# A change to a kernel

A Trainium2 kernel in Tile for eight cores. Each change is traced through the code before it is run; then its result is given, and at the end why.

## The inputs

From the reference program:

~~~python
kernel_name = 'mk_decoder_preln_d1_seqx_r8_3c7f6a'
~~~

The reference program's inputs, by name, type and shape, before any split over the cores:

~~~text
x: bfloat16 [64, 128, 128]
ctx_1024: bfloat16 [64, 77, 128]
L0_attn_Wq: bfloat16 [128, 128]
L0_attn_bq: bfloat16 [128]
L0_attn_Wk: bfloat16 [128, 128]
L0_attn_bk: bfloat16 [128]
L0_attn_Wv: bfloat16 [128, 128]
L0_attn_bv: bfloat16 [128]
L0_attn_Wo: bfloat16 [128, 128]
L0_attn_bo: bfloat16 [128]
L0_xattn_Wq: bfloat16 [16, 128, 8]
L0_xattn_bq: bfloat16 [16, 8]
L0_xattn_Wk: bfloat16 [16, 128, 8]
L0_xattn_bk: bfloat16 [16, 8]
L0_xattn_Wv: bfloat16 [16, 128, 8]
L0_xattn_bv: bfloat16 [16, 8]
L0_xattn_Wo: bfloat16 [128, 128]
L0_xattn_bo: bfloat16 [128]
L0_ffn_router_w: bfloat16 [128, 8]
L0_ffn_up_w: bfloat16 [7, 128, 512]
L0_ffn_gate_w: bfloat16 [7, 128, 512]
L0_ffn_down_w: bfloat16 [7, 512, 128]
L0_ffn_shared_up_w: bfloat16 [128, 512]
L0_ffn_shared_gate_w: bfloat16 [128, 512]
L0_ffn_shared_down_w: bfloat16 [512, 128]
~~~

## The kernel

This version passes the check below. Parts that the changes do not touch are left out, as marked.

~~~python
import numpy as np
import ml_dtypes
import concourse.bass as bass
from concourse import mybir
from concourse.libnrt import get_dma_mask_from_physical, logical_to_physical_core_id, PhysicalAddress
BF = mybir.dt.bfloat16
F32 = mybir.dt.float32
I32 = mybir.dt.int32
U16 = mybir.dt.uint16
ACT = mybir.ActivationFunctionType
OP = mybir.AluOpType
AX = mybir.AxisListType
PSUM = bass.MemoryType.PSUM
ALL = ("core_a", "core_b", "hbm")
NB, S, D, H, DH, T = 8, 128, 128, 16, 8, 77
NE, HID = 8, 512
RW = 132
NOV = 7
SCALE = DH ** -0.5
SHIFT = 32.0
BOUND2 = ((74.0 + SHIFT) / SCALE) ** 2
def input_shard_spec():
    return {"x": (ALL, None, None), "ctx_1024": (ALL, None, None)}
def _consts():
# ... lines 25 to 41 left out
    rows = [1024 * e8, 8 - e8,
            np.tile(128 * (s7 + 1), (7, 1)).ravel(),
# ... lines 44 to 47 left out
    cr = np.concatenate([np.tile(row, (128, 1)), p[:, None] + 128.0 * e8[None, :]], 1).astype(np.float32)
    ci = np.tile(np.arange(1024, dtype=np.float16), (128, 1))
    return cb, cf, cr, ci
def kernel(tc, ins, outs):
# ... lines 52 to 54 left out
    NR = cr_np.shape[1]
# ... lines 56 to 59 left out
    disp = nc.dram_tensor("disp", [NE * 1024, RW], U16)
    from contextlib import ExitStack
    with ExitStack() as es:
        cp = es.enter_context(tc.tile_pool(name="const", bufs=1))
        wk = es.enter_context(tc.tile_pool(name="work", bufs=2))
        x_sb = cp.tile([128, NB, D], BF, name="x_sb")
        xr = ins["x"][:, :, :].rearrange("b s d -> s b d")
        cb = cp.tile([128, 512], BF, name="cb")
        cf = cp.tile([128, 260], F32, name="cf")
        wq = cp.tile([128, 4, 128], BF, name="wq")
        brow = cp.tile([1, 8, 128], BF, name="brow")
        ctx_sb = cp.tile([T, NB, D], BF, name="ctx_sb")
        xw = cp.tile([128, 4, 128], BF, name="xw")
        rw = cp.tile([128, NE], BF, name="rw")
        upw = cp.tile([128, NE, HID], BF, name="upw")
        gtw = cp.tile([128, NE, HID], BF, name="gtw")
        dnw = cp.tile([128, NE, 4, D], BF, name="dnw")
        def row(eng, i, ap):
            eng.dma_start(brow[:, i], ap.rearrange("(o d) -> o d", o=1))
        crow = cp.tile([128, 2, 128], BF, name="crow")
        rrow = cp.tile([128, 4, 128], BF, name="rrow")
        nc.vector.memset(rrow[:], 0.0)
        ones256 = cp.tile([128, 256], BF, name="ones256")
# ... lines 83 to 107 left out
        cr = cp.tile([128, NR], F32, name="cr")
        nc.sync.dma_start(cr[:], cr_d[:, :])
        zz = cp.tile([128, 14 * RW], U16, name="zz")
# ... lines 111 to 120 left out
        ci = cp.tile([128, 1024], mybir.dt.float16, name="ci")
# ... lines 122 to 128 left out
        wT = cp.tile([128, 6, 128], BF, name="wT")
        bcol = cp.tile([128, 8], F32, name="bcol")
        bcb = cp.tile([128, 6], BF, name="bcb")
        x1 = cp.tile([128, NB, D], F32, name="x1")
        x2 = cp.tile([128, NB, D], F32, name="x2")
        yT = cp.tile([128, 3, NB * S], BF, name="yT")
        vm = cp.tile([128, NB, H, 9], BF, name="vm")
        kT = cp.tile([128, NB * S], BF, name="kT")
        qbd = cp.tile([128, 2, 4, NB * S], BF, name="qbd")
        ctxT = cp.tile([128, NB * T], BF, name="ctxT")
        kxT = cp.tile([128, NB * T], BF, name="kxT")
        vx = cp.tile([T, NB, H, 9], BF, name="vx")
        rls = cp.tile([128, 8, 2, H], F32, name="rls")
        warm = cp.tile([128, 128], BF, name="warm")
        nc.vector.memset(warm[:], 0.0)
        gb = cp.tile([128, 8], F32, name="gb")
        kxm = cp.tile([128, 1], F32, name="kxm")
        half = cp.tile([128, 2], F32, name="half")
        nc.gpsimd.memset(half[:], -0.5)
        eps = cp.tile([128, 1], F32, name="eps")
# ... lines 149 to 151 left out
        stage = cp.tile([128, 8, NB * D], BF, name="stage")
        with tc.tile_pool(name="pt", bufs=1, space=PSUM) as pt, tc.tile_pool(name="spool", bufs=2, space=PSUM) as spool, \
                tc.tile_pool(name="opool", bufs=1, space=PSUM) as opool, tc.tile_pool(name="fpool", bufs=1, space=PSUM) as fpool, tc.tile_pool(name="ppool", bufs=8) as ppool, tc.tile_pool(name="hp", bufs=6) as hp:
            one11 = ones256[0:1, 0:1]
            def bias_cols(ps, lo, idx):
                for i, bi in enumerate(idx):
                    nc.tensor.matmul(ps[:, lo + i:lo + i + 1], brow[:, bi], one11, start=True, stop=True)
            def wprep_qk():
                wps = pt.tile([128, 512], F32, name="wps", tag="pa")
                nc.tensor.matmul(wps[:, 0:256], wq[:, 0], rot2, start=True, stop=True)
                nc.tensor.matmul(wps[:, 256:512], wq[:, 1], rot2, start=True, stop=True)
                fill(4)
                nc.scalar.copy(wT[:, 0:2].rearrange("p a b -> p (a b)"), wps[:, 0:256])
                nc.vector.tensor_copy(wT[:, 2:4].rearrange("p a b -> p (a b)"), wps[:, 256:512])
                b_ = rrow[0:1, 2:4].rearrange("p w (h z d) -> p (w h) z d", z=2, d=4)
                r_ = rrow[0:1, 0:2].rearrange("p w (h z d) -> p (w h) z d", z=2, d=4)
                nc.gpsimd.tensor_scalar(r_[:, :, 0], b_[:, :, 1], -1.0, 1.0, op0=OP.mult, op1=OP.mult)
                nc.gpsimd.tensor_copy(r_[:, :, 1], b_[:, :, 0])
            fpt = [fpool.tile([128, 512], F32, name="fp", tag="fp")]
            wtile = fpt[0][:, 384:512]
            def fill(n):
                for i in range(n):
                    nc.tensor.matmul(wtile, warm[:], warm[:], start=True, stop=True)
            def wprep_vo():
                wps = pt.tile([128, 512], F32, name="wps2", tag="pa")
                nc.tensor.matmul(wps[:, 0:128], wq[:, 2], ident, start=True, stop=True)
                nc.tensor.matmul(wps[:, 128:256], wq[:, 3], ident, start=True, stop=True)
                nc.scalar.copy(wT[:, 4:6].rearrange("p a b -> p (a b)"), wps[:, 0:256])
            def wprep_x1():
                bps = pt.tile([128, 512], F32, name="bps2", tag="pa")
                bias_cols(bps, 0, [4, 2, 6])
                late.append(lambda: nc.scalar.copy(bcol[:, 4:5], bps[:, 0:1]))
                late.append(lambda: nc.scalar.copy(bcb[:, 4:6], bps[:, 1:3]))
            def wprep_x2():
                bps = pt.tile([128, 512], F32, name="bps3", tag="pa")
                nc.tensor.matmul(bps[0:1, 0:128], bcb[:, 4:5], wT[:, 5], start=True, stop=True)
                nc.tensor.matmul(bps[0:1, 128:256], bcb[:, 5:6], xw[:, 3], start=True, stop=True)
                late.append(lambda: nc.scalar.copy(crow[0:1].rearrange("p a b -> p (a b)"), bps[0:1, 0:256]))
            def ln_stats(src, ps, fin=True):
                n = 2 * len(ps)
                mv = wk.tile([128, 6, 2], F32, name="mv", bufs=6)
                st = wk.tile([128, 6, 6], F32, name="st", bufs=4)
                for i in range(n):
                    nc.vector.bn_stats(st[:, i], src[:, 2 * ps[0] + i])
                for i in range(n):
                    nc.vector.bn_aggr(mv[:, i], st[:, i])
                rstd = wk.tile([128, 6], F32, name="rstd", bufs=6)
                if fin:
                    ln_rstd(mv, rstd, n)
                return mv, rstd
            def ln_parts(src, p):
                mv = wk.tile([128, 6, 2], F32, name="mv", bufs=6)
                st = wk.tile([128, 6, 6], F32, name="st", bufs=4)
                rstd = wk.tile([128, 6], F32, name="rstd", bufs=6)
                nc.vector.bn_stats(st[:, 0], src[:, 2 * p])
                return [lambda: nc.vector.bn_stats(st[:, 1], src[:, 2 * p + 1]), lambda: nc.vector.bn_aggr(mv[:, 0], st[:, 0]),
                        lambda: nc.vector.bn_aggr(mv[:, 1], st[:, 1])], (mv, rstd)
            def ln_rstd(mv, rstd, n=2):
                lv = wk.tile([128, 6], F32, name="lv", bufs=4)
                nc.scalar.activation(lv[:, 0:n], mv[:, 0:n, 1], ACT.Ln, bias=eps[:])
                nc.scalar.activation(rstd[:, 0:n], lv[:, 0:n], ACT.Exp, scale=-0.5)
            def ln_rstd_pool(mv, rstd):
                ve = wk.tile([128, 2], F32, name="ve", bufs=4)
                nc.gpsimd.tensor_scalar(ve[:], mv[:, 0:2, 1], 1e-5, 1.0, op0=OP.add, op1=OP.mult)
                nc.gpsimd.tensor_tensor(rstd[:, 0:2], ve[:], half[:], op=OP.pow)
            def ln_y(src, p, mv, rstd, o, eng, y=None):
                if y is None:
                    y = wk.tile([128, 2, D], BF, name="y", bufs=4)
                if eng == "pool":
                    nm = wk.tile([128, 2], F32, name="nm", bufs=4)
                    nc.gpsimd.tensor_scalar(nm[:], mv[:, o:o + 2, 0], -1.0, 1.0, op0=OP.mult, op1=OP.mult)
                for i in range(2):
                    if eng == "pool":
                        nc.gpsimd.tensor_scalar(y[:, i], src[:, 2 * p + i], nm[:, i:i + 1], rstd[:, o + i:o + i + 1], op0=OP.add, op1=OP.mult)
                    else:
                        nc.vector.tensor_scalar(y[:, i], src[:, 2 * p + i], mv[:, o + i, 0:1], rstd[:, o + i:o + i + 1], op0=OP.subtract, op1=OP.mult)
                return y
            def ln_tp(y, eng):
                tp = pt.tile([128, 512], BF, name="tp", tag="pa" if eng == "act" else "pd")
                for i in range(2):
                    nc.tensor.transpose(tp[:, i * 128:(i + 1) * 128], y[:, i, 0:D], ident)
                return tp
            late = []
            def flush():
                for f in late:
                    f()
                del late[:]
            def ln_t(y, p, ph, eng):
                tp = ln_tp(y, eng)
                dst = yT[:, ph, p * 256:(p + 1) * 256]
                if eng == "act":
                    late.append(lambda: nc.scalar.copy(dst, tp[:, 0:256]))
                else:
                    nc.vector.tensor_copy(dst, tp[:, 0:256])
            def masks(ph, p, qr, hv, npool=0):
                for j in range(4):
                    qo = qbd[:, ph, j, p * 256:(p + 1) * 256]
                    if j < npool:
                        nc.gpsimd.tensor_scalar(qo, qr[:], hv[:, j:j + 1], 1.0, op0=OP.mult, op1=OP.mult)
                    else:
                        nc.vector.tensor_scalar(qo, qr[:], hv[:, j:j + 1], None, op0=OP.mult)
            def square(sq, src, eng):
                eng.tensor_tensor(sq, src, src, op=OP.mult)
            def guard(ph, p, qr, sq, npool=0, between=()):
                n = 2 - ph
                np_ = pt.tile([128, n, 256], F32, name="n2", tag="pd")
                nc.tensor.matmul(np_[:].rearrange("p a q -> p (a q)"), blk, sq[:, 0:n].rearrange("p a q -> p (a q)"), start=True, stop=True)
                mq = wk.tile([128, 2], F32, name="mq", bufs=3)
                nc.vector.tensor_reduce(mq[:, 0:n], np_[:], axis=AX.X, op=OP.max)
                fs = list(between)
                if fs:
                    fs.pop(0)()
                g_ = gb[:, 4 * ph + p:4 * ph + p + 1]
                nc.vector.tensor_tensor(g_, mq[:, 0:1], kxm[:] if ph else mq[:, 1:2], op=OP.mult)
                if fs:
                    fs.pop(0)()
                hv = wk.tile([128, 4], F32, name="hv", bufs=3)
                nc.vector.scalar_tensor_tensor(hv[:], g_.to_broadcast([128, 4]), BOUND2, hm, op0=OP.is_le, op1=OP.mult)
                if fs:
                    fs.pop(0)()
                masks(ph, p, qr, hv, npool)
            def proj(p, w, tag="pd"):
                ps = slice(p * 256, (p + 1) * 256)
                qp = pt.tile([128, 2, 256], F32, name="qp", tag=tag)
                for z in range(2):
                    nc.tensor.matmul(qp[:, z], rrow[:, w if z else 2 + w], ones256[:], start=True, stop=False)
                    nc.tensor.matmul(qp[:, z], wT[:, 2 * w + z], yT[:, 0, ps], start=False, stop=True)
                return qp
            def rope(p, w, qp, dst):
                tt = wk.tile([128, 2, 256], BF, name="tt", bufs=4)
                nc.vector.tensor_tensor(tt[:].rearrange("p z (b s) -> p z b s", b=2), qp[:].rearrange("p z (b s) -> p z b s", b=2),
                                        csT.unsqueeze(2).to_broadcast([128, 2, 2, 128]), op=OP.mult)
                nc.vector.tensor_tensor(dst, tt[:, 0], tt[:, 1], op=OP.add)
            def query(p):
                return wk.tile([128, 256], BF, name="qr", bufs=4), wk.tile([128, 2, 256], BF, name="sq", bufs=4)
            def keys(p):
                return kT[:, p * 256:(p + 1) * 256]
            def prep_v(p):
                vp = pt.tile([128, 2, 128], F32, name="vp", tag="pa")
                for i in range(2):
                    nc.tensor.matmul(vp[:, i], yT[:, 0, (2 * p + i) * 128:(2 * p + i + 1) * 128], wT[:, 4], start=True, stop=True)
                late.append(lambda: nc.scalar.copy(vm[:, 2 * p:2 * p + 2, :, 0:8].rearrange("p b h d -> p (b h) d"), vp[:].rearrange("p b (h d) -> p (b h) d", h=H)))
            def xproj(p, qr):
                qp = pt.tile([128, 256], F32, name="xqp", tag="pd")
                nc.tensor.matmul(qp[:], xw[:, 0], yT[:, 1, p * 256:(p + 1) * 256], start=True, stop=True)
                nc.vector.tensor_scalar(qr[:], qp[:], bcol[:, 4:5], None, op0=OP.add)
            def ctx_s():
                prep["sqk"] = wk.tile([128, NB * T], BF, name="sqk", bufs=1)
                prep["mk"] = wk.tile([128, 2], F32, name="mk", bufs=1)
                square(prep["sqk"][:], kxT[:], nc.vector)
            def ctx_n(g):
                np_ = pt.tile([128, 512], F32, name="n2k", tag="pd")
                nc.tensor.matmul(np_[:, 0:4 * T], blk, prep["sqk"][:, g * 4 * T:(g + 1) * 4 * T], start=True, stop=True)
                mk = prep["mk"]
                nc.vector.tensor_reduce(mk[:, g:g + 1], np_[:, 0:4 * T], axis=AX.X, op=OP.max)
                if g == 1:
                    nc.vector.tensor_tensor(kxm[:], mk[:, 0:1], mk[:, 1:2], op=OP.max)
            def ctx_t():
                tp = pt.tile([128, 640], BF, name="ctp", tag="pa")
                for b in range(NB):
                    nc.tensor.transpose(tp[:, b * 80:b * 80 + T], ctx_sb[:, b], ident[0:T, 0:T])
                late.append(lambda: nc.scalar.copy(ctxT[:].rearrange("p (b t) -> p b t", b=8), tp[:].rearrange("p (b t) -> p b t", b=8)[:, :, 0:T]))
            def ctx_k(g):
                n4 = 4 * T
                kp = pt.tile([128, 512], F32, name="ckp", tag="pa")
                if g == 0:
                    bias_cols(kp, 400, [5])
                nc.tensor.matmul(kp[:, 0:n4], xw[:, 1], ctxT[:, g * n4:(g + 1) * n4], start=True, stop=True)
                if g == 0:
                    late.append(lambda: nc.scalar.copy(bcol[:, 5:6], kp[:, 400:401]))
                late.append(lambda: nc.scalar.activation(kxT[:, g * n4:(g + 1) * n4], kp[:, 0:n4], ACT.Identity, bias=bcol[:, 5:6]))
            def ctx_v(g):
                vp = pt.tile([128, 4, 128], F32, name="cvp", tag="pa")
                for b in range(4):
                    nc.tensor.matmul(vp[0:T, b], ctxT[:, (4 * g + b) * T:(4 * g + b + 1) * T], xw[:, 2], start=True, stop=True)
                late.append(lambda: nc.scalar.copy(vx[:, 4 * g:4 * g + 4, :, 0:8].rearrange("p b h d -> p (b h) d"), vp[0:T].rearrange("p b (h d) -> p (b h) d", h=H)))
            cfg = [(kT, vm, 128, x_sb, x1), (kxT, vx, T, x1, x2)]
            pbs, sps, fps = {}, {}, {}
            def score(t, k):
                ph, p = divmod(t, 4)
                kt, nk = cfg[ph][0], cfg[ph][2]
                b = 2 * p + k // 2
                sp = sps[t, k] = spool.tile([128, 2, 4, 128], F32, name="sp", tag="sp")
                for gg in range(2):
                    g = 2 * (k % 2) + gg
                    nc.tensor.matmul(sp[0:nk, gg], kt[32 * g:32 * g + 32, b * nk:(b + 1) * nk],
                                     qbd[32 * g:32 * g + 32, ph, :, b * 128:(b + 1) * 128], start=True, stop=True)
            def expo(t, k):
                ph, p = divmod(t, 4)
                nk = cfg[ph][2]
                if k % 2 == 0:
                    pbs[t, k // 2] = ppool.tile([128, H, 128], BF, name="pb")
                sp = sps.pop((t, k))
                pq = pbs[t, k // 2][0:nk, 8 * (k % 2):8 * (k % 2) + 8]
                nc.scalar.activation(pq.rearrange("p h q -> p (h q)"), sp[0:nk].rearrange("p a h q -> p (a h q)"), ACT.Exp, scale=SCALE, bias=-SHIFT)
                if ph == 0:
                    nc.gpsimd.affine_select(pq, pq, pattern=[[0, 8], [1, 128]], compare_op=OP.is_ge, fill=0.0, base=0, channel_multiplier=-1)
            def av(t, bi):
                ph, p = divmod(t, 4)
                vt, nk = cfg[ph][1:3]
                if bi == 0:
                    fps[t, 0] = opool.tile([128, 2, H, 9], F32, name="ol", tag="ol")
                pb = pbs.pop((t, bi))
                for h in range(H):
                    nc.tensor.matmul(fps[t, 0][:, bi, h], pb[0:nk, h], vt[:, 2 * p + bi, h], start=True, stop=True)
            def norm(t):
                ol = fps.pop((t, 0))
                rl = rls[:, t]
                nc.vector.reciprocal(rl, ol[:, :, :, 8])
                on = fps[t, 1] = wk.tile([128, 2, H, 8], BF, name="on", bufs=3)
                nc.vector.tensor_tensor(on[:], ol[:, :, :, 0:8], rl.unsqueeze(3).to_broadcast([128, 2, H, 8]), op=OP.mult)
            def otr(t, act=False):
                on = fps.pop((t, 1))
                fp = fps[t, 2] = fpt[0]
                tp = fp[:, 0:128].bitcast(BF)
                for bi in range(2):
                    nc.tensor.transpose(tp[:, bi * 128:(bi + 1) * 128], on[:, bi].rearrange("p h d -> p (h d)"), ident)
                oT = fps[t, 3] = wk.tile([128, 256], BF, name="oT", bufs=3)
                (nc.scalar.copy if act else nc.vector.tensor_copy)(oT[:], tp[:, 0:256])
            def wout(t):
                ph, p = divmod(t, 4)
                fp, oT = fps.pop((t, 2)), fps.pop((t, 3))
                wo = wT[:, 5] if ph == 0 else xw[:, 3]
                res, dst = cfg[ph][3:]
                yp = fp[:, 128:384].rearrange("p (b d) -> p b d", b=2)
                for bi in range(2):
                    nc.tensor.matmul(yp[:, bi], ones_r, crow[:, ph], start=True, stop=False)
                    nc.tensor.matmul(yp[:, bi], oT[:, bi * 128:(bi + 1) * 128], wo, start=False, stop=True)
                nc.vector.tensor_tensor(dst[:, 2 * p:2 * p + 2], yp, res[:, 2 * p:2 * p + 2], op=OP.add)
            oh = cp.tile([128, NB, NE], BF, name="oh")
            yext = []
            for p in range(4):
                ye_ = cp.tile([128, 2, RW], BF, name=f"yext{p}")
                yext.append(ye_)
            scat = []
            def router(p, tag="pd"):
                lp = pt.tile([128, 2, 2, NE], F32, name="lp", tag=tag)
                mx, m2, sm, pr = [wk.tile([128, 2], F32, name=n) for n in ("mx", "m2", "sm", "pr")]
                lm, ex, rr, ps = [wk.tile([128, 2, NE], F32, name=n) for n in ("lm", "ex", "rr", "ps")]
                sl = wk.tile([128, 2], I32, name="sl")
                ohp = oh[:, 2 * p:2 * p + 2]
                pos = lp[:, 1]
                wide = lambda v: v[:].unsqueeze(2).to_broadcast([128, 2, NE])
                def r0():
                    for i in range(2):
                        b = 2 * p + i
                        nc.tensor.matmul(lp[:, 0, i], yT[:, 2, b * 128:(b + 1) * 128], rw[:], start=True, stop=True)
                    nc.vector.tensor_reduce(mx[:], lp[:, 0], axis=AX.X, op=OP.max)
                def r1():
                    nc.vector.tensor_tensor(lm[:], lp[:, 0], wide(mx), op=OP.subtract)
                    nc.scalar.activation(ex[:], lm[:], ACT.Exp)
                def r2():
                    nc.vector.scalar_tensor_tensor(rr[:], lm[:], 0.0, c_ramp.unsqueeze(1).to_broadcast([128, 2, NE]), op0=OP.is_ge, op1=OP.mult)
                def r3():
                    nc.vector.tensor_reduce(m2[:], rr[:], axis=AX.X, op=OP.max)
                def r4():
                    nc.vector.tensor_tensor(ohp, rr[:], wide(m2), op=OP.is_equal)
                    nc.tensor.matmul(pos.rearrange("p i e -> p (i e)"), tri, ohp.rearrange("p i e -> p (i e)"), start=True, stop=False, skip_group_check=True)
                    for j in range(2 * p):
                        nc.tensor.matmul(pos, ones_r, oh[:, j:j + 1].to_broadcast([128, 2, NE]), start=False, stop=False, skip_group_check=True)
                    nc.tensor.matmul(pos[:, 1], ones_r, oh[:, 2 * p], start=False, stop=True, skip_group_check=True)
                def e3():
                    nc.vector.tensor_reduce(sm[:], ex[:], axis=AX.X, op=OP.add)
                def e4():
                    nc.vector.reciprocal(pr[:], sm[:])
                def e5():
                    nc.vector.tensor_single_scalar(yext[p][:].bitcast(F32)[:, :, 64], pr[:], 2.0, op=OP.mult)
                def p0():
                    nc.vector.tensor_tensor(ps[:], pos, c_reg.unsqueeze(1).to_broadcast([128, 2, NE]), op=OP.add)
                def p1():
                    nc.vector.tensor_tensor(ps[:], ps[:], ohp, op=OP.mult)
                def p2():
                    with nc.allow_low_precision("row indices below 8192 are exact"):
                        nc.vector.tensor_reduce(sl[:], ps[:], axis=AX.X, op=OP.add)
                def sc():
                    for i in range(2):
                        ins_ = nc.gpsimd.indirect_dma_start(out=disp[:, :], out_offset=bass.IndirectOffsetOnAxis(ap=sl[:, i:i + 1], axis=0),
                                                            in_=yext[p][:, i].bitcast(U16), in_offset=None)
                        for prev in scat:
                            tc.declare_no_dep(ins_.ins, prev.ins, reason="the rows of distinct tokens are distinct")
                        scat.append(ins_)
                return [r0, r1, r2, r3, r4, e3, p0, e4, p1, e5, p2, sc]
            def run(fs):
                for f in fs:
                    f()
            hs = {}
            def hidden_mm(g, c):
                gs = slice(g * 512, (g + 1) * 512)
                gu = spool.tile([128, 2, 512], F32, name="gu", tag="sp")
                nc.tensor.matmul(gu[:, 0], gtw[:, 7, c * 128:(c + 1) * 128], yT[:, 2, gs], start=True, stop=True)
                nc.tensor.matmul(gu[:, 1], upw[:, 7, c * 128:(c + 1) * 128], yT[:, 2, gs], start=True, stop=True)
                sg = hp.tile([128, 512], BF, name="sg")
                nc.scalar.activation(sg[:], gu[:, 0], ACT.Silu)
                hs[g, c] = gu, sg
            def hidden_hd(g, c):
                gu, sg = hs[g, c]
                hd = hs[g, c] = hp.tile([128, 512], BF, name="hd", bufs=10)
                nc.vector.tensor_tensor(hd[:], gu[:, 1], sg[:], op=OP.mult)
            def residual(q):
                xb = hs[q] = hp.tile([128, 2, 128], BF, name="xb", bufs=4)
                nc.gpsimd.tensor_copy(xb[:], x2[:, 2 * q:2 * q + 2])
            def down(g):
                a = hs["acc", g] = fpool.tile([128, 4, 128], F32, name="acc1", tag="fp") if g else opool.tile([128, 4, 128], F32, name="acc0", tag="ol")
                for i in range(4):
                    o = 256 * (i // 2) + i % 2
                    for c in range(4):
                        nc.tensor.matmul(a[:, i], hs[g, c][:, o:o + 255:2], dnw[:, 7, c], start=(c == 0 and i == 0), stop=False, skip_group_check=True)
                for q in (2 * g, 2 * g + 1):
                    for bi in range(2):
                        for j in range(2):
                            nc.tensor.matmul(a[64 * bi:64 * bi + 64, (q % 2) * 2 + j], ident[:, j:128:2], hs[q][:, bi], start=False, stop=False, skip_group_check=True)
            def check():
                rf = rls[:].rearrange("p t b h -> p (t b h)")
                ok = cp.tile([128, 264], BF, name="ok")
                okp = cp.tile([128, 1], BF, name="okp")
                def c0():
                    nc.vector.tensor_single_scalar(ok[:, 256:264], gb[:], BOUND2, op=OP.is_le)
                    nc.vector.tensor_single_scalar(ok[:, 0:256], rf, 1e-36, op=OP.is_ge)
                def c1():
                    nc.vector.scalar_tensor_tensor(ok[:, 0:256], rf, 1e30, ok[:, 0:256], op0=OP.is_le, op1=OP.mult)
                def c2():
                    nc.vector.tensor_reduce(okp[:], ok[:], axis=AX.X, op=OP.min)
                def c3():
                    okn = pt.tile([1, 1], F32, name="okn", tag="pd")
                    nc.tensor.matmul(okn[:], okp[:], ones256[:, 0:1], start=True, stop=True)
                    nc.vector.tensor_copy(flag[:], okn[:])
                return [c0, c1, c2, c3]
            flag = cp.tile([1, 1], I32, name="flag")
            def plan(between=()):
                fs = list(between)
                def gap():
                    if fs:
                        fs.pop(0)()
                tot = pt.tile([128, NE], F32, name="tot", tag="pd")
                for i in range(NB):
                    nc.tensor.matmul(tot[:], ones_r, oh[:, i], start=(i == 0), stop=(i == NB - 1))
                sc = wk.tile([1, 8, 64], F32, name="sc", bufs=1)
                NT = sc[:, 1, 0:7]
                nc.vector.tensor_tensor(sc[:, 0, 0:49].rearrange("o (e k) -> o e k", k=7), tot[0:1, 0:7].unsqueeze(2).to_broadcast([1, 7, 7]),
                                        c_thr[0:1].rearrange("o (e k) -> o e k", k=7), op=OP.is_gt)
                nc.vector.tensor_reduce(NT, sc[:, 0, 0:49].rearrange("o (e k) -> o e k", k=7), axis=AX.X, op=OP.add)
                gap()
                nc.vector.tensor_tensor(sc[:, 2, 0:42].rearrange("o (e f) -> o e f", f=7), NT.unsqueeze(1).to_broadcast([1, 6, 7]),
                                        c_le[0:1].rearrange("o (e f) -> o e f", f=7), op=OP.mult)
                nc.vector.tensor_reduce(sc[:, 3, 0:6], sc[:, 2, 0:42].rearrange("o (e f) -> o e f", f=7), axis=AX.X, op=OP.add)
                gap()
                ind = sc[:, 4, 0:42].rearrange("o (s e) -> o s e", e=6)
                nc.vector.tensor_tensor(ind, sc[:, 3, 0:6].unsqueeze(1).to_broadcast([1, 7, 6]), c_s[0:1].rearrange("o (s e) -> o s e", e=6), op=OP.is_le)
                nc.vector.tensor_reduce(sc[:, 5, 0:7], ind, axis=AX.X, op=OP.add)
                gap()
                nc.vector.tensor_tensor(sc[:, 6, 0:42].rearrange("o (s e) -> o s e", e=6), ind, NT[:, 0:6].unsqueeze(1).to_broadcast([1, 7, 6]), op=OP.mult)
                nc.vector.tensor_reduce(sc[:, 7, 0:7], sc[:, 6, 0:42].rearrange("o (s e) -> o s e", e=6), axis=AX.X, op=OP.add)
                gap()
                dyn = wk.tile([1, 2, 8], I32, name="dyn", bufs=1)
                nc.vector.tensor_single_scalar(dyn[:, 0, 0:7], sc[:, 5, 0:7], 512.0, op=OP.mult)
                nc.vector.scalar_tensor_tensor(sc[:, 7, 8:15], sc[:, 7, 0:7], -128.0, c_row[0:1], op0=OP.mult, op1=OP.add)
                nc.vector.scalar_tensor_tensor(dyn[:, 1, 0:7], sc[:, 5, 0:7], 1024.0, sc[:, 7, 8:15], op0=OP.mult, op1=OP.add)
                while fs:
                    gap()
                return dyn
            def slow_scores(t, bi):
                ph, p = divmod(t, 4)
                kt, nk = cfg[ph][0], cfg[ph][2]
                b = 2 * p + bi
                pb = pbs[t, bi] = ppool.tile([128, H, 128], BF, name="pb")
                for g in range(4):
                    sp = spool.tile([128, 2, 4, 128], F32, name="sp", tag="sp")
                    for j in range(4):
                        nc.tensor.matmul(sp[:, 0, j, 0:nk], qbd[32 * g:32 * g + 32, ph, j, b * 128:(b + 1) * 128],
                                         kt[32 * g:32 * g + 32, b * nk:(b + 1) * nk], start=True, stop=True)
                    ss = wk.tile([128, 4, 128], F32, name="ss")
                    nc.vector.tensor_copy(ss[:, :, 0:nk], sp[:, 0, :, 0:nk])
                    if ph == 0:
                        nc.gpsimd.affine_select(ss[:], ss[:], pattern=[[0, 4], [-1, 128]], compare_op=OP.is_ge, fill=-3.0e38, base=0, channel_multiplier=1)
                    smx = wk.tile([128, 4], F32, name="smx")
                    nc.vector.tensor_reduce(smx[:], ss[:, :, 0:nk], axis=AX.X, op=OP.max)
                    nc.vector.tensor_tensor(ss[:, :, 0:nk], ss[:, :, 0:nk], smx[:].unsqueeze(2).to_broadcast([128, 4, nk]), op=OP.subtract)
                    pn = wk.tile([128, 4, 128], BF, name="pn")
                    nc.scalar.activation(pn[:, :, 0:nk], ss[:, :, 0:nk], ACT.Exp, scale=SCALE)
                    tq = spool.tile([128, 2, 4, 128], F32, name="sp", tag="sp")
# ... lines 532 to 535 left out
            def slow():
                for i in range(4):
                    nc.sync.dma_start(disp[i * 1792:(i + 1) * 1792, :].rearrange("(p j) c -> p (j c)", p=128), zz[:])
                del scat[:]
                hs.clear()
                fpt[0] = fpool.tile([128, 512], F32, name="fp", tag="fp")
                for t in range(8):
                    ph, p = divmod(t, 4)
                    qr, _ = query(p)
                    if ph == 0:
                        rope(p, 0, proj(p, 0), qr[:])
                    else:
                        mv, rs = ln_stats(x1, [p])
                        ln_t(ln_y(x1, p, mv, rs, 0, "dve"), p, 1, "dve")
# ... lines 550 to 557 left out
                for p in range(4):
                    mv, rs = ln_stats(x2, [p])
                    ln_y(x2, p, mv, rs, 0, "dve", yext[p][:, :, 0:D])
                    ln_t(yext[p], p, 2, "dve")
                    run(router(p))
            E_ = mybir.EngineType
            with tc.manual_schedule(engines={E_.PE, E_.Activation, E_.DVE, E_.Pool}):
                lnx, prep, ys = {}, {}, {}
                def prep_q(p, act=False):
                    qp = proj(p, 0)
                    prep[p] = qr, sq = query(p)
                    if act:
                        nc.scalar.square(sq[:, 0], qp[:, 0])
                    rope(p, 0, qp, qr[:])
                    if not act:
                        square(sq[:, 0], qr[:], nc.vector)
                def prep_k(p, act=False):
                    kp = proj(p, 1, "pa" if act else "pd")
                    if act:
                        nc.scalar.square(prep[p][1][:, 1], kp[:, 0])
                    rope(p, 1, kp, keys(p))
                    if not act:
                        square(prep[p][1][:, 1], keys(p), nc.vector)
                fill(26)
                mv0, rs0 = ln_stats(x_sb, [0])
                wprep_qk()
# ... lines 584 to 586 left out
                mv3, rs3 = ln_stats(x_sb, [1, 2, 3])
                fill(4)
                prep_q(0, True)
                prep_k(0, True)
# ... lines 591 to 600 left out
                FILL = [2, 2, 2, 2, 0, 0, 0, 0]
                side = {(0, 0): lambda: ln_t(ys.pop(2), 2, 0, "act"), (0, 1): lambda: prep_v(1), (0, 2): lambda: ln_t(ys.pop(3), 3, 0, "act"),
                        (0, 3): wprep_x1, (1, 0): wprep_x2, (1, 1): ctx_t, (1, 2): lambda: ctx_k(0), (1, 3): lambda: ctx_k(1),
                        (2, 0): lambda: prep_v(2), (2, 2): lambda: ctx_v(0), (2, 3): lambda: ctx_v(1), (3, 0): lambda: prep_v(3)}
                prepare = {(0, 0): lambda: prep_k(1), (0, 1): lambda: guard(0, 1, *prep[1]), (0, 2): lambda: prep_q(2), (0, 3): lambda: prep_k(2),
                           (1, 0): lambda: guard(0, 2, *prep[2]), (1, 2): lambda: prep_q(3), (1, 3): lambda: prep_k(3), (2, 0): lambda: guard(0, 3, *prep[3]),
                           (2, 1): ctx_s, (2, 2): lambda: ctx_n(0), (2, 3): lambda: ctx_n(1)}
                def beat(t, k):
                    expo(t, k)
                    flush()
                    if (t, k) != (7, 3):
                        score(*divmod(4 * t + k + 1, 4))
                def extra(t, k):
                    for d in (side, prepare):
                        if (t, k) in d:
                            d[t, k]()
                for t in range(8):
# ... lines 618 to 622 left out
                    if t >= 2:
                        wout(t - 2)
                        src, q = (x1, t - 2) if t < 6 else (x2, t - 6)
                        if t < 3 or t == 7:
                            lnx[t - 2] = ln_stats(src, [q], False)
                        else:
                            between, lnx[t - 2] = ln_parts(src, q)
                    extra(t, 0)
                    beat(t, 1)
                    if 3 <= t < 7:
                        guard(1, t - 3, *prep[t + 1], between=between)
                    if t > 0:
                        av(t - 1, 0)
                    extra(t, 1)
                    if t == 7:
                        r0 = router(0)
                        run(r0[0:2])
                    fill(FILL[t])
                    beat(t, 2)
                    if t >= 2:
                        (ln_rstd if t < 5 or t == 7 else ln_rstd_pool)(*lnx[t - 2])
                        ys[t - 2] = ln_y(src, q, lnx[t - 2][0], lnx[t - 2][1], 0, "pool",
                                         yext[q][:, :, 0:D] if t >= 6 else None)
                    if t == 7:
                        run(r0[2:])
                    if t > 0:
                        av(t - 1, 1)
                        norm(t - 1)
                    extra(t, 2)
                    fill(FILL[t])
                    beat(t, 3)
                    if t > 0:
                        otr(t - 1)
                    if 2 <= t < 7:
                        ln_t(ys.pop(t - 2), q, 1 if t < 6 else 2, "dve")
                    extra(t, 3)
                    if t >= 4:
# ... lines 660 to 670 left out
                l2 = ln_stats(x2, [2], False)
                r1 = router(1)
                run(r1[0:4])
                wout(7)
                ln_rstd(*l2)
                ln_y(x2, 2, *l2, 0, "pool", yext[2][:, :, 0:D])
                run(r1[4:7])
                l3 = ln_stats(x2, [3], False)
                run(r1[7:])
                ln_t(yext[2], 2, 2, "act")
                flush()
                ln_rstd(*l3)
                ln_y(x2, 3, *l3, 0, "dve", yext[3][:, :, 0:D])
                ln_t(yext[3], 3, 2, "act")
                r2 = router(2)
                run(r2[0:1])
                flush()
                run(r2[1:5])
                r3 = router(3, "pa")
                run(r3[0:1])
                for a, b in zip(r2[5:], r3[1:]):
                    run([b, a])
                nc.scalar.preload_act_table_set("silu_and_others")
                for c in (0, 1):
                    hidden_mm(0, c)
                fill(12)
                run(r3[len(r2) - 4:])
                for q in range(4):
                    residual(q)
                for c in (0, 1):
                    hidden_hd(0, c)
                def both(g, c):
                    hidden_mm(g, c)
                    hidden_hd(g, c)
                dyn = plan([lambda g=g, c=c: both(g, c) for g, c in ((0, 2), (0, 3), (1, 0), (1, 1), (1, 2))] + [lambda: down(0), lambda: both(1, 3)])
            fin = cp.tile([128, NB, D], BF, name="fin")
            ye = cp.tile([128, 14, RW], U16, name="ye")
            yet = cp.tile([128, 14, 128], BF, name="yet")
            def experts(dyn, aside=()):
                aside = list(aside)
                nc.sync.dma_start(ye[:, 0:7], disp[0:7168, :].rearrange("(e r p) c -> r p e c", e=7, p=128)[0])
                _, ex_off = nc.values_load_multi_w_load_instructions(dyn[0:1, 0, 0:7], engines=[mybir.EngineType.PE], min_val=0, max_val=6 * 512)
                for k, (eng, et) in enumerate([(nc.sync, mybir.EngineType.SP), (nc.scalar, mybir.EngineType.Activation)]):
                    lo, hi = [(0, 7), (7, 7)][k]
                    if lo == hi:
                        continue
                    _, rb = nc.values_load_multi_w_load_instructions(dyn[0:1, 1, lo:hi], engines=[et], min_val=0, max_val=7040)
                    for s_ in range(lo, hi):
                        eng.dma_start(ye[:, 7 + s_], disp[bass.ds(rb[s_ - lo], 128), :])
                gw, uw, dw = [w[:].rearrange(r) for w, r in ((gtw, "p e h -> p (e h)"), (upw, "p e h -> p (e h)"), (dnw, "p e c d -> p (e c d)"))]
                tiles = {}
                def slots(lo, hi):
                    tp = pt.tile([128, 512], BF, name="tpe", tag="pa")
                    for s_ in range(lo, hi):
                        nc.tensor.transpose(tp[:, (s_ - lo) * 128:(s_ - lo + 1) * 128], ye[:, s_].bitcast(BF)[:, 0:128], ident)
                    nc.scalar.copy(yet[:, lo:hi].rearrange("p s q -> p (s q)"), tp[:, 0:(hi - lo) * 128])
                def weights(s_):
                    if s_ < 7:
                        return lambda m, c: m[:, s_ * 512 + c * 128:s_ * 512 + (c + 1) * 128]
                    return lambda m, c: m[:, bass.ds(ex_off[s_ - 7] + c * 128, 128)]
                def tile_hidden(s_):
                    w = weights(s_)
                    pm = hp.tile([128, 1024], BF, name="pm", bufs=5)
                    nc.vector.tensor_scalar(pm[:], ci[:], ye[:, s_].bitcast(F32)[:, 65:66], None, op0=OP.is_equal)
                    gu = spool.tile([128, 2, 512], F32, name="gu", tag="sp")
                    for c in range(4):
                        nc.tensor.matmul(gu[:, 0, c * 128:(c + 1) * 128], w(gw, c), yet[:, s_], start=True, stop=True)
                    for c in range(4):
                        nc.tensor.matmul(gu[:, 1, c * 128:(c + 1) * 128], w(uw, c), yet[:, s_], start=True, stop=True)
                    sg = hp.tile([128, 512], BF, name="sg")
                    nc.scalar.activation(sg[:], gu[:, 0], ACT.Silu)
                    hd = hp.tile([128, 512], BF, name="hd", bufs=10)
                    nc.vector.tensor_tensor(hd[:], gu[:, 1], sg[:], op=OP.mult)
                    tiles[s_] = [w, pm, hd]
                def tile_down(s_):
                    w, pm, hd = tiles[s_]
                    rp = pt.tile([128, 512], F32, name="rp", tag=("pd", "pa")[s_ % 2])
                    for c in range(4):
                        nc.tensor.matmul(rp[:, 0:128], hd[:, c * 128:(c + 1) * 128], w(dw, c), start=(c == 0), stop=(c == 3))
                    rs_ = hp.tile([128, 128], BF, name="rs")
                    nc.scalar.activation(rs_[:], rp[:, 0:128], ACT.Copy, scale=ye[:, s_].bitcast(F32)[:, 64:65])
                    tiles[s_].append(rs_)
                def combine(s_):
                    _, pm, _, rs_ = tiles.pop(s_)
                    for i in range(NB):
                        o = 256 * (i // 2) + i % 2
                        nc.tensor.matmul(hs["acc", i // 4][:, i % 4], pm[:, o:o + 255:2], rs_[:], start=False, stop=(s_ == 13), skip_group_check=True)
                with tc.manual_schedule(engines={E_.PE, E_.Activation, E_.DVE, E_.Pool}):
                    for g in range(2):
                        for c in range(4):
                            if (g, c) not in hs:
                                hidden_mm(g, c)
                                hidden_hd(g, c)
                        for q in (2 * g, 2 * g + 1):
                            if q not in hs:
                                residual(q)
                        if ("acc", g) not in hs:
                            down(g)
                    slots(0, 4)
                    slots(4, 7)
                    for s_ in range(14 + 3):
                        if s_ < 14:
                            tile_hidden(s_)
                        if 0 <= s_ - 2 < 14:
                            tile_down(s_ - 2)
                        if s_ >= 7 and aside:
                            aside.pop(0)()
                        if s_ in (4, 5):
                            slots(*((7, 11), (11, 14))[s_ - 4])
                        if s_ >= 3:
                            combine(s_ - 3)
                    for g in range(2):
                        nc.scalar.copy(fin[:, g * 4:(g + 1) * 4], hs["acc", g][:])
            experts(dyn, check())
            good = nc.values_load(flag[0:1, 0:1], min_val=0, max_val=128)
            with tc.If(good < 128, preferred_fallthrough_block=False):
                slow()
                dyn = plan()
                experts(dyn)
        ov = out[:, :, :].rearrange("(r b) s d -> r (b s d)", r=8).rearrange("r (a q f) -> q r a f", a=4, q=128)
        finv = fin[:].rearrange("p (a j) d -> p a (j d)", j=2)
        stv = stage[:].rearrange("p r (a f) -> p r a f", a=4)
        with tc.collective(replica_groups=[list(range(8))], shared_outs=[stage[:]], sems=2) as cc:
            for g in range(2):
                for arm in tc.SwitchCoreId([mybir.EngineType.Pool], n=128):
# ... lines 796 to 799 left out
                    if rank == 0:
                        tot = 0
                        for r in range(1, 8):
                            src = logical_to_physical_core_id(base + r, arm.node_id_4)
                            tot += bin(get_dma_mask_from_physical(src, tgt)).count("1")
                        if g == 0:
                            cc.wait_entry_barrier(synchronizes=[stage[:]])
                        cc.wait_inc(cc.sems[g], tot, acquire=[sg_])
                    else:
                        ta = PhysicalAddress.from_phys(tgt)
                        cc.remote_dma(sg_[:, rank], finv[:, 2 * g:2 * g + 2], remote_sem=cc.sems[g], pid=ta.pnc, routing_id=ta.rid,
# ... lines 811 to 815 left out
~~~

## The check

Each version is built for the chip and then run in the instruction-level simulator with its race detector on. The run must end, and the outputs must be finite and agree with the reference within bounds. A version can fail by a data race, a semaphore race, a deadlock, NaN or inf, wrong values, a read of memory that it has not written, or a refusal by the build. The simulator fills memory that was never written with NaN and refuses most reads of bytes that still belong to an earlier tile. Tile gives a tile its slot at its first write; tiles of one tag take their slots in the order in which the code first writes them, while other ready work may be reordered; a deadlock over slots is found when the kernel is built.

## Change 1, to the kernel above

~~~diff
--- before.py
+++ after.py
@@ -437,16 +437,20 @@
             hs = {}
             def hidden_mm(g, c):
                 gs = slice(g * 512, (g + 1) * 512)
-                gu = spool.tile([128, 2, 512], F32, name="gu", tag="sp")
-                nc.tensor.matmul(gu[:, 0], gtw[:, 7, c * 128:(c + 1) * 128], yT[:, 2, gs], start=True, stop=True)
-                nc.tensor.matmul(gu[:, 1], upw[:, 7, c * 128:(c + 1) * 128], yT[:, 2, gs], start=True, stop=True)
+                if (4 * g + c) % 3 == 2:
+                    gp, up = [pt.tile([128, 512], F32, name="gu_" + t_, tag=t_) for t_ in ("pa", "pd")]
+                else:
+                    gu = spool.tile([128, 2, 512], F32, name="gu", tag="sp")
+                    gp, up = gu[:, 0], gu[:, 1]
+                nc.tensor.matmul(gp[:, 0:512], gtw[:, 7, c * 128:(c + 1) * 128], yT[:, 2, gs], start=True, stop=True)
+                nc.tensor.matmul(up[:, 0:512], upw[:, 7, c * 128:(c + 1) * 128], yT[:, 2, gs], start=True, stop=True)
                 sg = hp.tile([128, 512], BF, name="sg")
-                nc.scalar.activation(sg[:], gu[:, 0], ACT.Silu)
-                hs[g, c] = gu, sg
+                nc.scalar.activation(sg[:], gp[:, 0:512], ACT.Silu)
+                hs[g, c] = up, sg
             def hidden_hd(g, c):
-                gu, sg = hs[g, c]
-                hd = hs[g, c] = hp.tile([128, 512], BF, name="hd", bufs=10)
-                nc.vector.tensor_tensor(hd[:], gu[:, 1], sg[:], op=OP.mult)
+                up, sg = hs[g, c]
+                hd = hs[g, c] = hp.tile([128, 512], BF, name="hd", bufs=14)
+                nc.vector.tensor_tensor(hd[:], up[:, 0:512], sg[:], op=OP.mult)
             def residual(q):
                 xb = hs[q] = hp.tile([128, 2, 128], BF, name="xb", bufs=4)
                 nc.gpsimd.tensor_copy(xb[:], x2[:, 2 * q:2 * q + 2])
@@ -477,18 +481,19 @@
                     nc.vector.tensor_copy(flag[:], okn[:])
                 return [c0, c1, c2, c3]
             flag = cp.tile([1, 1], I32, name="flag")
-            def plan(between=()):
+            def plan(between=(), tag="pd"):
                 fs = list(between)
                 def gap():
                     if fs:
                         fs.pop(0)()
-                tot = pt.tile([128, NE], F32, name="tot", tag="pd")
+                tot = pt.tile([128, NE], F32, name="tot", tag=tag)
                 for i in range(NB):
                     nc.tensor.matmul(tot[:], ones_r, oh[:, i], start=(i == 0), stop=(i == NB - 1))
                 sc = wk.tile([1, 8, 64], F32, name="sc", bufs=1)
                 NT = sc[:, 1, 0:7]
                 nc.vector.tensor_tensor(sc[:, 0, 0:49].rearrange("o (e k) -> o e k", k=7), tot[0:1, 0:7].unsqueeze(2).to_broadcast([1, 7, 7]),
                                         c_thr[0:1].rearrange("o (e k) -> o e k", k=7), op=OP.is_gt)
+                gap()
                 nc.vector.tensor_reduce(NT, sc[:, 0, 0:49].rearrange("o (e k) -> o e k", k=7), axis=AX.X, op=OP.add)
                 gap()
                 nc.vector.tensor_tensor(sc[:, 2, 0:42].rearrange("o (e f) -> o e f", f=7), NT.unsqueeze(1).to_broadcast([1, 6, 7]),
@@ -680,29 +685,30 @@
                 ln_t(yext[2], 2, 2, "act")
                 flush()
                 ln_rstd(*l3)
+                r2 = router(2)
+                run(r2[0:2])
                 ln_y(x2, 3, *l3, 0, "dve", yext[3][:, :, 0:D])
+                run(r2[2:4])
                 ln_t(yext[3], 3, 2, "act")
-                r2 = router(2)
-                run(r2[0:1])
                 flush()
-                run(r2[1:5])
+                run(r2[4:7])
                 r3 = router(3, "pa")
                 run(r3[0:1])
-                for a, b in zip(r2[5:], r3[1:]):
+                for a, b in zip(r2[7:], r3[1:]):
                     run([b, a])
                 nc.scalar.preload_act_table_set("silu_and_others")
+                fill(6)
                 for c in (0, 1):
                     hidden_mm(0, c)
-                fill(12)
-                run(r3[len(r2) - 4:])
+                run(r3[len(r2) - 6:])
                 for q in range(4):
                     residual(q)
-                for c in (0, 1):
-                    hidden_hd(0, c)
-                def both(g, c):
-                    hidden_mm(g, c)
-                    hidden_hd(g, c)
-                dyn = plan([lambda g=g, c=c: both(g, c) for g, c in ((0, 2), (0, 3), (1, 0), (1, 1), (1, 2))] + [lambda: down(0), lambda: both(1, 3)])
+                order = [(g, c) for g in range(2) for c in range(4)]
+                def piece(k):
+                    if k + 2 < 8:
+                        hidden_mm(*order[k + 2])
+                    hidden_hd(*order[k])
+                dyn = plan([lambda k=k: piece(k) for k in range(8)])
             fin = cp.tile([128, NB, D], BF, name="fin")
             ye = cp.tile([128, 14, RW], U16, name="ye")
             yet = cp.tile([128, 14, 128], BF, name="yet")
@@ -739,7 +745,7 @@
                         nc.tensor.matmul(gu[:, 1, c * 128:(c + 1) * 128], w(uw, c), yet[:, s_], start=True, stop=True)
                     sg = hp.tile([128, 512], BF, name="sg")
                     nc.scalar.activation(sg[:], gu[:, 0], ACT.Silu)
-                    hd = hp.tile([128, 512], BF, name="hd", bufs=10)
+                    hd = hp.tile([128, 512], BF, name="hd", bufs=14)
                     nc.vector.tensor_tensor(hd[:], gu[:, 1], sg[:], op=OP.mult)
                     tiles[s_] = [w, pm, hd]
                 def tile_down(s_):
@@ -764,13 +770,13 @@
                         for q in (2 * g, 2 * g + 1):
                             if q not in hs:
                                 residual(q)
-                        if ("acc", g) not in hs:
-                            down(g)
                     slots(0, 4)
                     slots(4, 7)
                     for s_ in range(14 + 3):
                         if s_ < 14:
                             tile_hidden(s_)
+                        if s_ < 2:
+                            down(s_)
                         if 0 <= s_ - 2 < 14:
                             tile_down(s_ - 2)
                         if s_ >= 7 and aside:
~~~

### Trace

1. The diff in its order, without judgement.
 - `hidden_mm`: for k = 4g+c with k % 3 == 2 (k = 2, 5) the gate goes to a one-bank tile of tag "pa" and the up product to one of tag "pd". Other k keep the two-bank `gu` of tag "sp". `hs[g, c]` now holds `up, sg`.
 - `hidden_hd`: reads `up[:, 0:512]`; `hd` goes from 10 slots to 14.
 - `plan`: new parameter `tag`, default "pd"; one more `gap()` after the compare that reads `tot`.
 - Tail of the routing: `router(2)` starts before `ln_y(x2, 3, ...)`; the zip begins at `r2[7:]`; the rest of r3 starts at `len(r2) - 6`.
 - `fill(12)` becomes `fill(6)` and moves ahead of `hidden_mm`; `both` becomes `piece`, eight gaps; `down(0)` leaves `plan`.
 - `tile_hidden`: `hd` also has 14 slots.
 - `experts`: `down(s_)` for s_ = 0, 1 after `tile_hidden(s_)`, without the "acc" test.

2. Banks. "pa" and "pd" are one bank each, "sp" has two slots of two banks, "ol" and "fp" one each: 1+1+4+1+1 = 8. The new tiles are `[128, 512]` F32 = 2048 bytes, one bank, under existing tags. Nothing is added. Each matmul writes 512 columns, within one bank. ACT reads "pa" and DVE reads "pd", as those engines may, and `hd`'s product has one PSUM input.

3. Does `tot` in "pd" survive until read? Its eight matmuls are emitted first, and the compare on `tot[0:1, 0:7]` is its only reader. The first `gap()` stands after that compare. `piece(0)` calls `hidden_mm(0, 2)`, whose `up` takes "pd"; it needs the DVE compare, which is earlier on DVE and depends only on `tot` and constants. No later line reads `tot`.

4. Is "pa" free for k = 2? `r3 = router(3, "pa")` put `lp` there. Its last reader is `p0`, index 6 of the list `[r0, r1, r2, r3, r4, e3, p0, e4, p1, e5, p2, sc]`. `run(r3[len(r2) - 6:])` is `r3[6:]`, and it runs before `plan`. The zip pairs `r2[7:12]` with `r3[1:6]`, five each, so indices 0, 1 to 5 and 6 to 11 of r3 run exactly once. For r2: 0:2, 2:4, 4:7, 7:12, also once each.

5. Could the earlier start of r2 read something not yet made? `r0` for p = 2 reads `yT[:, 2, 512:768]`, copied by the `flush()` just before. Its `lp` takes "pd"; the earlier user, router(1), ran `p0` in `r1[4:7]`. `ln_t(yext[3], 3, 2, "act")` takes "pa", not "pd", and its copy is flushed before `r3`'s `lp` takes "pa". `r4` of p = 2 needs `oh` columns 0 to 3, from routers 0 and 1, both complete. `r4` of p = 3 needs columns 4 and 5, written by `r2[4]` before the zip. In the zip, `e4` needs `sm` from `e3`, at `r2[5]`, already run. The two-slot `wk` tags hold only routers 2 and 3 at once, since `run(r1[7:])` finished router 1. The Exp work of r2 and r3 is emitted before the preload of the Silu set. This reordering holds.

6. Slots over the pieces, where a wait cycle would show. Before `plan`: k = 0, 1 hold both "sp" slots.
 - piece(0): k = 2 in pa/pd, then `hidden_hd` of k = 0 frees an "sp" slot.
 - piece(1): k = 3 takes it; `hidden_hd` of k = 1 frees the other.
 - piece(2): k = 4 takes that; `hidden_hd` of k = 2 reads "pd" and frees it.
 - piece(3): k = 5 takes pa (Silu of k = 2 is earlier on ACT) and pd; k = 3 is freed.
 - piece(4): k = 6 takes the slot of k = 3; k = 4 is freed. piece(5): k = 7 takes that; `hidden_hd` of k = 5.
 - piece(6), piece(7): no new matmul; k = 6 and 7 are consumed.
 Each allocation follows its releaser in the emitted order, so the manual order can advance. `sg` has 6 slots with at most three waiting. Five gaps plus `while fs` use all eight pieces.

7. With `down` later, do `hd` slots run out? Eight hidden tiles are live when `tile_hidden(0)` adds a ninth; `down(0)` then reads four. `tile_hidden(1)` adds a tenth and `down(1)` reads the other four. Fourteen slots exceed that, and `xb` has four slots for q = 0..3.

8. Are the accumulators ready for `combine`? `combine(0)` comes at s_ = 3, after both downs at s_ = 0 and 1. `down` opens the bank with `start=(c == 0 and i == 0)`. The Trainium skill's PSUM page says such a matmul clears the whole bank's written bits on the quadrants it writes, so the later columns overwrite, then accumulate. `acc1` shares "fp" with `fpt[0]`; the moved `fill(6)` and `wout(7)` precede it. `acc0` follows the normalisation tiles in "ol".

9. The second `experts(dyn)`. `slow` does `hs.clear()`, so the loops rebuild all eight hidden tiles in turn, each `hidden_mm` followed by its `hidden_hd`; k = 2 and 5 meet "pd" after `plan`'s compare. `down` again runs for both g, and the old accumulators were read by the `fin` copies. In the first call no one sets "acc" earlier, so dropping the test changes nothing there. `slow` is partly left out.

10. Space: `hd` grows 4 × 1024 = 4096 bytes. Printed constants: through `ones256` 36896; `cr` about 656, `zz` 3696, `ci` 2048; `wT` to `rls` about 42444; `warm`, small ones and `stage` about 16688; `oh`, `yext`, `fin`, `ye`, `yet`, check tiles about 12102; near 114530. `ppool` 32768. `hp`: 6144 + 14336 + 2048 + 10240 + 1536 = 34304. `wk` near 26700. The sum is about 208300 bytes, perhaps 209100 with padding, against about 212992 usable. It fits by roughly 3.8 KB. Tiles in left-out lines could use that margin, so this stays a residual risk, not a finding.

11. Weighing. No unordered access, lost accumulation or slot cycle came out. The riskiest new access is `up` of k = 2 into the bank of `tot`; the compare on `tot`, which stands ahead of every `gap()`, closes it. The remaining doubt is SBUF room. The forecast is that the version builds and agrees with the reference.

Verdict before the run: it passes the check (chance of passing: 86 in 100).

### Result

The version passed the check.

## Why change 1 passed

A near version deadlocked:

~~~text
concourse.bass_interp.DeadlockException: Deadlock detected!
Tile tot_1449 (needed by I-1450, InstMatmult from kernel.py::491) is waiting for a slot of tag 'pd' of pool 'pt' (bufs=1); all of that tag's slots are held by gu_pd_1435.
If the tiles on a line above must be live at the same time, raise bufs= for their tag or give some of them another tag.
Core 0, ins I-1451, InstMatmult from kernel.py::491 deadlocked waiting for instruction I-1450, InstMatmult from kernel.py::491 to start in instruction I-1451
Core 0, ins I-1452, InstMatmult from kernel.py::491 deadlocked waiting for instruction I-1451, InstMatmult from kernel.py::491 to start in instruction I-1452
[cut]
~~~

From that version to this one:

~~~diff
--- before.py
+++ after.py
@@ -494,4 +494,5 @@
                 nc.vector.tensor_tensor(sc[:, 0, 0:49].rearrange("o (e k) -> o e k", k=7), tot[0:1, 0:7].unsqueeze(2).to_broadcast([1, 7, 7]),
                                         c_thr[0:1].rearrange("o (e k) -> o e k", k=7), op=OP.is_gt)
+                gap()
                 nc.vector.tensor_reduce(NT, sc[:, 0, 0:49].rearrange("o (e k) -> o e k", k=7), axis=AX.X, op=OP.add)
                 gap()
@@ -708,7 +709,5 @@
                         hidden_mm(*order[k + 2])
                     hidden_hd(*order[k])
-                piece(0)
-                piece(1)
-                dyn = plan([lambda k=k: piece(k) for k in range(2, 8)])
+                dyn = plan([lambda k=k: piece(k) for k in range(8)])
             fin = cp.tile([128, NB, D], BF, name="fin")
             ye = cp.tile([128, 14, RW], U16, name="ye")
~~~

Rule, from the code and the message: tag "pd" of `pt` has one slot, and under `tc.manual_schedule` the emitted order on PE and DVE stands, so the instruction that frees the slot must not stand, on its engine, behind one that depends on the next tile of that tag.

The place that could break is `tot` against the up tile of k = 2. Here `plan` is entered with no piece run: `tot` takes "pd" after router 2's `p0` has read its `lp`. Its only reader, the `OP.is_gt` compare, is emitted next. Only then does a `gap()` run `piece(0)`, whose `hidden_mm(0, 2)` takes "pd"; `piece(2)` reads it before k = 5 takes the slot again.

The near version ran `piece(0)` and `piece(1)` before `plan`. `piece(0)` filled "pd" for k = 2, but its reader `hidden_hd(0, 2)` is in `piece(2)`, reached only from a gap behind the compare on `tot`. So `tot` waited for a slot whose release stood behind `tot`'s own reader. The message names it: `tot_1449` waits, the slot "held by gu_pd_1435"; I-1451 and I-1452 queue behind I-1450. That is a cycle of slots, found before any program exists. Passing all eight pieces through `plan(...)` keeps `tot` first.

On a chip. No chip run of this version is shown, and a pass in the simulator leaves that open.

The trace in hindsight. Steps 3 and 6 decided it: `tot` is emitted, read and done before `piece(0)` takes "pd", and every later taker follows its releaser. Recounted: eight banks, r2 and r3 each run once over twelve entries, five gaps plus the `while fs` trips for eight pieces, at most nine live `hd` tiles against 14 slots (step 7's tenth comes after `down(0)` has read four), and a space sum of about 208300 bytes. Step 10 rests partly on a guess, since `NR` comes from left-out lines; the accepted build settles that doubt. Step 9 rests partly on left-out lines of `slow`; whether that branch ran is not shown, and it stays not run as far as the result tells.

To carry over. When work spread through gaps borrows a one-slot PSUM tag under a manual schedule, check that the borrower's last reader is emitted before the next tile of that tag is first written, including tiles of the routine that hosts the gaps.
